# A change to a kernel

A Trainium2 kernel in raw Bass. Each change is traced through the code before it is run; then its result is given, and at the end why.

## The inputs

From the reference program:

~~~python
kernel_name = 'mk_adj_resnorm_d4_adj_r2_9172c1'
~~~

The reference program's inputs, by name, type and shape:

~~~text
x: float32 [4096, 128]
adj: float32 [4096, 4096]
L0_gnn_kernel: float32 [128, 128]
L0_gnn_bias: float32 [128]
L0_gnn_beta: float32 [4096]
L1_gnn_W1: float32 [128, 20]
L1_gnn_b1: float32 [20]
L1_gnn_W2: float32 [20, 20]
L1_gnn_b2: float32 [20]
L1_gnn_W3: float32 [20, 128]
L1_gnn_b3: float32 [128]
L2_gnn_W: float32 [128, 128]
L2_gnn_b: float32 [128]
L3_gnn_W_l: float32 [128, 128]
L3_gnn_W_r: float32 [128, 128]
L3_gnn_W_h: float32 [128, 128]
L3_gnn_W_g: float32 [128, 128]
L3_gnn_gamma: float32 [1]
~~~

## The kernel

This version passes the check below. Parts that the changes do not touch are left out, as marked.

~~~python
from contextlib import ExitStack
import numpy as np
from collections import namedtuple
import concourse.bass as bass
from concourse import mybir
F32 = mybir.dt.float32
F32R = mybir.dt.float32r
ALU = mybir.AluOpType
ACT = mybir.ActivationFunctionType
AX_X = mybir.AxisListType.X
P = 128
N = 4096
D = 128
H = 20
HA = H + 1
NB = N // P
CB = 4
CW = CB * P
NC = NB // CB
GB = 2
NG = NB // GB
TW = GB * CW
NSWEEP = 6
NARROW = (1, 2, 3)
FLAT = (0, 1, 2, 3)
S4, S5 = 4, 5
RAW = 8
HL = 4
XP = 4
EPS = 1e-5
SQRT_GUARD = 1e-8
GQ = N // CW
KP = NB // 2
PW = 2 * CW
NT = GQ * KP
SUB_AT = 18
# ... lines 37 to 43 stand in the diff
    "h1": (1, 2), "dinv0": (0,), "deg": (0,), "inv": (0,), "dg2": (0,), "t1": (0, 3, 4),
    "resid": (0, 3), "b3": (3,), "lb": (3,), "bst": (0, 3, 4), "agg": (0, 3, 4), "var": (0, 3, 4), "std": (0, 3, 4),
    "rc": (0, 3, 4), "rstd": (0, 3, 4), "norm": (0, 3, 4), "xt": (0, 3), "ht": (5,), "uw": (0, 1, 2),
    "vw": (3,), "xfin": (5,), "mm1": range(6), "rr": (0,), "mm2": (1, 2), "tx": (0, 3), "mu": (0, 3),
}
def summed(s):
    return "t1" if s == 4 else "resid"
def done(stage, s, r):
    return r + (1 + NC * sum(q < s for q in STAGES[stage]))
ORDER = (tuple(range(NC)), tuple(reversed(range(NC))), tuple(range(NC)), tuple(reversed(range(NC))))
AHEAD = (1, 2, 2)
LATE = (0, 1, 2, 3)
FILL = {4: (4, 5), 5: (5,)}
KEPT = tuple((c, c + 1) if c + 1 < NC else (c, c - 1) for c in range(NC))
Item = namedtuple("Item", "d h kept fused seq")
def row(s, r):
    return ORDER[s][r] if s in FLAT else r
def joined(s, c, d):
    return s < len(AHEAD) and used(s, c, d) and ORDER[s].index(c) - ORDER[s].index(d) >= AHEAD[s]
# ... lines 63 to 66 left out
def order_of(s, c):
# ... lines 68 to 70 left out
    if s == 0:
# ... lines 72 to 76 left out
        last = [c - 1]
    else:
        last = [d for d in (c + 1, c - 1, c) if d in mine and d in KEPT[c]]
        if s == 1:
            mine.reverse()
    mine = [d for d in mine if d not in last] + last
# ... lines 83 to 120 left out
def sums_through(c, n):
    return sum(len(PLAIN[q]) - 1 for q in range(c)) + max(PLAIN[c].index(n), 1)
def split_no_0(c, n):
    return SPLIT_LIST.index((c, n))
STORES = [(s, r) for s in FLAT for r in range(NC) if any(i.fused for i in ITEMS[s, r])]
def row_end(s, r):
    return [(q, t) for q, t in sorted(ITEMS) if q == 0 or ITEMS[q, t][-1].kept].index((s, r)) + 1
def stored(s, c):
    return STORES.index((s, ORDER[s].index(c))) + 1 if (s, ORDER[s].index(c)) in STORES else 0
def same_bank(s, r):
    return max((n + 1 for n, (q, t) in enumerate(STORES) if (q, t) < (s, r) and t % 2 == r % 2), default=0)
def build(nc, adj_s, x_dram, beta_in, ident_in, comb_in, w, out):
    with ExitStack() as ctx:
        def sb(name, shape, dt=F32, on=ctx):
            return on.enter_context(nc.sbuf_tensor(name, shape, dt))
# ... lines 136 to 141 left out
        w1 = sb("w1", [P, H])
        w2 = sb("w2", [H, H])
        w3 = sb("w3", [P, D])
        w_l2 = sb("w_l2", [P, D])
        w_q, w_k, w_h, w_g = (sb(n, [P, D]) for n in ("w_q", "w_k", "w_h", "w_g"))
        bias0 = sb("bias0", [P, D])
        bias3, bias_l2 = sb("bias3", [P, D]), sb("bias_l2", [P, D])
        b1, b2 = sb("b1", [H, 1]), sb("b2", [H, 1])
        gamma = sb("gamma", [P, 1])
        beta = sb("beta", [P, NB])
        dinv = sb("dinv", [P, NB])
        sq, deg, inv, dg2 = (sb(n, [P, CB]) for n in ("sq", "deg", "inv", "dg2"))
        stats = sb("stats", [P, CB, 6])
        mv = sb("mv", [P, CB, 2])
        ve, std, rstd, nmr = (sb(n, [P, CB]) for n in ("ve", "std", "rstd", "nmr"))
# ... lines 157 to 165 stand in the diff
        o_s = sb("o_s", [P, CW])
        o_s_rest = sb("o_s_rest", [P, NB * HA - CW])
        with ExitStack() as narrow:
            kept_x = sb("kept_x", [P, 4, TW], F32, narrow)
        with ExitStack() as early:
            t0_hi = sb("t0_hi", [P, HL, TW], F32R, early)
        xf = sb("xf", [P, NB * D])
        with ExitStack() as swp:
            with ExitStack() as narrow:
                kept_s = sb("kept_s", [P, 4, TW], F32, narrow)
            st_hi = sb("st_hi", [P, NB * D], F32R, swp)
            with ExitStack() as narrow:
                kept_l = sb("kept_l", [P, 4, TW], F32, narrow)
            st_lo = sb("st_lo", [P, NB * D], F32R, swp)
            raw = sb("raw", [P, RAW, TW], F32, swp)
            with ExitStack() as narrow:
# ... lines 182 to 184 left out
            with ExitStack() as narrow:
                kept_e = sb("kept_e", [P, 4, TW], F32, narrow)
            with ExitStack() as early:
                x_hi = sb("x_hi", [P, NB * D], F32R, early)
            st5_hi = sb("st5_hi", [P, NB * D], F32R, swp)
            with ExitStack() as early:
                x_lo = sb("x_lo", [P, NB * D], F32R, early)
            with ExitStack() as narrow:
                kept_late = sb("kept_late", [P, 4, TW], F32, narrow)
            st5_lo = sb("st5_lo", [P, NB * D], F32R, swp)
            sums = sb("sums", [P, NC, CW], F32, swp)
            at = sb("at", [P, CW], F32, swp)
            xb = sb("xb", [P, CW], F32, swp)
            xt = sb("xt", [P, CW], F32, swp)
            xs = sb("xs", [P, CW], F32, swp)
            bx = sb("bx", [P, CW], F32, swp)
            rsum = sb("rsum", [P, TW], F32, swp)
# ... lines 202 to 210 stand in the diff
                ring = sb("ring", [P, RING, PW], F32, plain)
            ring_lo = sb("ring_lo", [P, RING, PW], F32R, att)
            bt = sb("bt", [P, CW], F32, att)
            q_hi = sb("q_hi", [P, 2, CW], F32R, att)
            q_lo = sb("q_lo", [P, 2, CW], F32R, att)
            k0_hi = sb("k0_hi", [P, CW], F32R, att)
            k0_lo = sb("k0_lo", [P, CW], F32R, att)
            m4, lrec, lg = (sb(n, [P, CB], F32, att) for n in ("m4", "lrec", "lg"))
            stats_a = sb("stats_a", [P, CB, 6], F32, att)
            ve_a, std_a, rstd_a, nmr_a = (sb(n, [P, NB], F32, att) for n in ("ve_a", "std_a", "rstd_a", "nmr_a"))
        h_b = rsum[:, 0:NB * H]
        row_folded = sums[:, 0, :]
        row_picker = comb[:, H:HA]
        w_t = bx
        w_qk, w_hg = k0, w_l2
        acc01 = ctx.enter_context(nc.psum_tensor("acc01", [P, PW], F32))
        acc = [acc01[:, 0:CW], acc01[:, CW:PW]]
        rs01 = ctx.enter_context(nc.psum_tensor("rs01", [P, PW], F32))
        e0, e1 = bank("e0"), bank("e1")
        e23 = ctx.enter_context(nc.psum_tensor("e23", [P, PW], F32))
        e2, e3 = e23[:, 0:CW], e23[:, CW:PW]
        ahead = [rs01[:, 0:CW], rs01[:, CW:PW]]
# ... lines 233 to 237 left out
        const_in, memset_done, out_done = sem("const_in"), sem("memset_done"), sem("out_done")
# ... lines 239 to 249 left out
        (wt_mm, wt_done, wt_mean, wt_scaled, wt_centred, qk_mm, qk_done, q_mm, q_hi_done,
         q_lo_done, k_hi_done, k_lo_done, v1_done, vh_done, vl_done, s_mm, s_copied, s_maxed,
         folded, mt_mm, m4_done, diag_done, row_mm, subbed, exped, ph_done, pl_done, pv_mm,
         bt_done, out_mm, lrec_done, lg_done, o1_done, o2_done, sa_done, mva_done, fin_ve,
         fin_std, fin_rc, fin_nmr, fin_x, fin_xa, l_mm) = (sem(n) for n in (
            "wt_mm wt_done wt_mean wt_scaled wt_centred qk_mm qk_done q_mm q_hi_done "
            "q_lo_done k_hi_done k_lo_done v1_done vh_done vl_done s_mm s_copied s_maxed "
            "folded mt_mm m4_done diag_done row_mm subbed exped ph_done pl_done pv_mm "
            "bt_done out_mm lrec_done lg_done o1_done o2_done sa_done mva_done fin_ve "
            "fin_std fin_rc fin_nmr fin_x fin_xa l_mm").split())
        def cols(t, c, width=CW):
            return t[:, c * width:(c + 1) * width] if isinstance(c, int) else t[:, bass.ds(c * width, width)]
# ... lines 262 to 298 left out
        def wait_slot(sp, s, c, g):
            if s == S4 and first(c) and g < RAW:
                sp.wait_ge(pe_tile, ring_through(T_WIDE - RAW + g))
            else:
                sp.wait_ge(lo_done, lo_no(s, c, g) - (RAW - 1))
        def wait_ring(sp, seq):
# ... lines 305 to 307 left out
            for c in range(NC):
                for n, i in enumerate(ITEMS[0, c]):
                    if i.seq == t:
                        if i.fused:
                            sp.wait_ge(pe_tile, JOINT_AT[c, n])
                            return
                        if (c, n) in SPLIT_LIST:
                            sp.wait_ge(lo_done, split_no_0(c, n) + 1)
                        else:
                            sp.wait_ge(pe_tile, SPLIT_AT[c, n])
                        sp.wait_ge(sum_done, sums_through(c, n))
                        return
            sp.wait_ge(pe_tile, ring_through(t))
# ... lines 321 to 325 left out
        def kept_tile(c, d, h):
            n = 2 * KEPT[c].index(d) + h
# ... lines 328 to 335 left out
                eng.wait_ge(raw_in[i.seq % RAW], 16 * (i.seq // RAW + 1))
            elif s == 0:
                eng.wait_ge(res_in, 64 * (c - len(LATE) + 1))
            elif s == 1 and c in LATE:
                eng.wait_ge(late_in[c], 64)
        def group(t, g):
            return t[:, g * GB * D:(g + 1) * GB * D]
        def block_of(t, b):
            return t[:, b * D:(b + 1) * D]
        def ticks(tick):
            for t in range(NT + LAG):
                tick(t)
        def slot(n):
            return ring[:, n % RING, :]
        def key_block(b):
# ... lines 351 to 360 stand in the diff
        TURNED = {r: [q for q in range(NC) if (q + 1 if q > 3 else q + 2) == r] for r in range(NC)}
        S4_PREPARED = {0: 2, 1: 1, 14: 0}
        LN_PARTS = ((0, NB - CB), (NB - CB, NB))
        ACT_FIRST, DVE_FIRST, ACT_SECOND = (0, 6), (6, 20), (20, NB - CB)
        DVE_LAST, ACT_LAST = (NB - CB, NB - 2), (NB - 2, NB)
        RESULT = (ACT_FIRST + ("fin_xa", 1), DVE_FIRST + ("fin_x", 1), ACT_SECOND + ("fin_xa", 2),
                  DVE_LAST + ("fin_x", 2), ACT_LAST + ("fin_xa", 3))
        def score_bank(t):
            return (rs01, e23, acc01)[t % 3] if t < KP - 1 else (e23, rs01)[t % 2]
        def same_bank_earlier(t):
            if t < 3:
                return None
            return t - 3 if t <= KP else t - 2
        def query_bank(i):
            return free_banks[(i - 1) % 2]
# ... lines 376 to 388 left out
        def h_blocks(s, c):
            if s == 2:
                return blocks(cols(h_b, c, CB * H))
            return blocks(cols(h_a, c, CB * HA))[:, :, 0:H]
        def alone(eng):
            eng.sem_inc(past_wait, 1)
        def wait_h(eng, s, d):
            eng.wait_ge(S["uw"], done("uw", s, ORDER[s].index(d)))
        block = ctx.enter_context(nc.Block())
        @block.sync
        def _(sp):
# ... lines 400 to 403 left out
            def load_kept(c):
                if c > len(LATE):
                    sp.wait_ge(res_in, 64 * (c - len(LATE)))
                for d in KEPT[c]:
                    for h in range(2):
                        sp.dma_start(kept_tile(c, d, h), tile(c, 2 * d + h)).then_inc(res_in, 16)
            def load_late():
                sp.wait_ge(pe_acc, NC)
                for c in reversed(LATE):
                    for d in KEPT[c]:
                        for h in range(2):
                            sp.dma_start(kept_tile(c, d, h), tile(c, 2 * d + h)).then_inc(late_in[c], 16)
            def flat(s, r):
# ... lines 417 to 419 left out
                for n, i in enumerate(ITEMS[s, r]):
                    g = 2 * i.d + i.h
                    if s == 0 and c == 0 and n % (NG // XP) == 0:
                        part_no = g * XP // NG
                        sp.dma_start(cols(x, part_no, NB * D // XP),
                                     cols(x_dram, part_no, NB * D // XP)).then_inc(x_in[part_no], 16)
                    if i.kept:
                        continue
                    if i.seq == first_of_1 + RAW:
                        load_late()
                    wait_ring(sp, i.seq)
                    sp.dma_start(raw[:, i.seq % RAW, :], tile(c, g)).then_inc(raw_in[i.seq % RAW], 16)
            first_of_1 = min(i.seq for r in range(NC) for i in ITEMS[1, r] if not i.kept)
            def step(s, c, par):
                if s in FLAT:
                    flat(s, c)
                    return
                for g in range(NG):
                    wait_slot(sp, s, c, g)
                    k = slot_no(s, c, g)
                    sp.dma_start(raw[:, k, :], tile(c, group_no(s, c, g))).then_inc(raw_in[k], 16)
# ... lines 441 to 447 stand in the diff
            pool.wait_ge(first_in, 16 * len(consts_first))
            pool.wait_ge(x_in[0], 16)
            def keep_old_x(s, c):
                if s == 5:
                    if first(c):
                        pool.wait_ge(S[summed(4)], done(summed(4), 4, NC - 1))
                    else:
                        pool.wait_ge(S["xfin"], done("xfin", 5, c) - 1)
                        pool.wait_ge(S["mm1"], done("mm1", 5, c) - 1)
                    pool.wait_ge(S["norm"], done("norm", 4, NC - 1))
                else:
                    if not (s == 0 and first(c)):
                        pool.wait_ge(S[summed(s)], done(summed(s), s, c) - 1)
                    if s in (3, 4) and first(c):
                        pool.wait_ge(S["norm"], done("norm", {3: 0, 4: 3}[s], NC - 1))
# ... lines 463 to 465 left out
                if s == 0:
                    nc.gpsimd.tensor_tensor(blocks(xb[:, :]), blocks(cols(x, c)), over_blocks(bias0[:, :]),
                                            ALU.add).then_inc(S["xb"], 1)
                else:
                    nc.gpsimd.tensor_copy(xb[:, :], cols(x, row(s, c))).then_inc(S["xb"], 1)
            def first_row(c):
                for n in range(NG):
# ... lines 473 to 477 left out
                    if n == 5:
# ... lines 479 to 481 left out
                        nc.gpsimd.tensor_tensor(blocks(bx[:, :]), blocks(cols(x, c)), spread(cols(beta, c, CB)),
                                                ALU.mult).then_inc(S["bx"], 1)
            def step(s, c, par):
                if s == 0:
                    first_row(c)
                    return
                ps, pc = before(s, c)
                if ps in STAGES["xb"]:
                    keep_old_x(ps, pc)
            chunks(pool, step)
            keep_old_x(5, NC - 1)
            def add_one(j):
                part = cols(x, j, 2 * CW)
                nc.gpsimd.tensor_tensor(blocks(part, NC), blocks(part, NC),
                                        ones_f[:, :].unsqueeze(1).broadcast_to([P, NC, D]),
                                        ALU.add).then_inc(v1_done, 1)
# ... lines 498 to 511 stand in the diff
            def stationary_hi(d):
                act.wait_ge(S["vw"], done("vw", 3, ORDER[3].index(d)))
                nc.scalar.activation(cols(st_hi, d), cols(v, d), ACT.Copy).then_inc(st_hi_done, 1)
            def stationary5_hi(d):
                act.wait_ge(S["norm"], done("norm", 4, d))
                nc.scalar.activation(cols(st5_hi, d), cols(x, d), ACT.Copy).then_inc(st5_hi_done, 1)
            def evacuate(s, c, par):
                if s in NARROW:
                    return
                if s == 0:
                    act.wait_ge(pe_acc, c + 1)
                else:
                    act.wait_ge(pe_tile, tile_no(s, c, NG - 1) + 1)
                if not (s == 0 and first(c)):
                    act.wait_ge(S["mm1"], done("mm1", s, c) - 1)
                nc.scalar.activation(at[:, :], acc[par][:, :], ACT.Copy).then_inc(S["at"], 1)
            def store_ahead(s, r):
# ... lines 529 to 533 left out
                nc.scalar.activation(sums[:, row(s, r), :], ahead[r % 2], ACT.Copy).then_inc(sums_done, 1)
            def second(s, c):
# ... lines 536 to 542 left out
                elif s == 5:
                    act.wait_ge(S["mm1"], done("mm1", s, c))
                    nc.scalar.activation(cols(v, c), e2[:, :], ACT.Copy).then_inc(S["ht"], 1)
# ... lines 546 to 549 left out
            def normalise(s, c):
                if s in STAGES["norm"]:
                    act.wait_ge(S["rstd"], done("rstd", s, c))
                    here = cols(x, row(s, c))
                    for b in range(CB):
                        i = nc.scalar.activation(block_of(here, b), block_of(xs, b), ACT.Identity,
                                                 bias=nmr[:, b:b + 1], scale=rstd[:, b:b + 1])
                    i.then_inc(S["norm"], 1)
            def transposed(s, c):
                if s in STAGES["xt"]:
# ... lines 560 to 562 left out
                    nc.scalar.activation(xt[:, :], e2[:, :], ACT.Copy).then_inc(S["xt"], 1)
            def next_h(s, c):
                if s in STAGES["uw"]:
# ... lines 566 to 569 left out
                    nc.scalar.activation(h_blocks(s + 1, row(s, c)), blocks(e3[:, 0:CB * H]),
                                         ACT.Copy).then_inc(S["uw"], 1)
            def operand_hi(part):
                act.wait_ge(x_in[part], 16)
                nc.scalar.activation(cols(x_hi, part, NB * D // XP), cols(x, part, NB * D // XP),
                                     ACT.Copy).then_inc(x_hi_done, 1)
            def first_row(c):
                for n, i in enumerate(ITEMS[0, c]):
                    if c == 0 and n % (NG // XP) == 0:
                        operand_hi(n * XP // NG)
                    if n in SPLIT_0[c]:
# ... lines 581 to 584 left out
                        nc.scalar.activation(t0_hi[:, u % HL, :], tile_of(0, c, i), ACT.Copy).then_inc(hi_done, 1)
# ... lines 586 to 627 left out
            def step(s, c, par):
# ... lines 629 to 635 left out
                for g in range(NG):
# ... lines 637 to 646 left out
                    nc.scalar.activation(t_hi[:, g % HL, :], raw[:, k, :], ACT.Copy).then_inc(hi_done, 1)
# ... lines 648 to 659 left out
                if s == 5 and first(c):
                    act.wait_ge(wt_mm, 1)
                    nc.scalar.activation(w_t[:, 0:3 * D], e1[:, 0:3 * D], ACT.Copy).then_inc(wt_done, 1)
                if s == 5 and isinstance(c, int) and c == 1:
                    act.wait_ge(qk_mm, 1)
                    nc.scalar.activation(w_qk[:, :], e1[:, 0:D], ACT.Copy)
                    nc.scalar.activation(w_hg[:, :], e1[:, D:2 * D], ACT.Copy).then_inc(qk_done, 1)
                    nc.scalar.activation(k0_hi[:, :], cols(v, 0), ACT.Copy).then_inc(k_hi_done, 1)
                    query_hi(0)
            def keys_hi(c):
                act.wait_ge(S["ht"], done("ht", 5, c))
                nc.scalar.activation(cols(k_hi, c - 1), cols(v, c), ACT.Copy).then_inc(k_hi_done, 1)
            def query_hi(i):
                act.wait_ge(q_mm, i + 1)
                nc.scalar.activation(q_hi[:, i % 2, :], query_bank(i)[:, :], ACT.Copy).then_inc(q_hi_done, 1)
            for dst, src in consts_first:
                nc.scalar.dma_start(dst[:, :], src).then_inc(first_in, 16)
            chunks(act, step)
            evacuate(5, NC - 1, 1)
            def values_hi(j):
                k = SPLIT[j]
                act.wait_ge(v1_done, 2 * k * D // (2 * CW) + 1)
                nc.scalar.activation(v_hi[:, j, :], x[:, 2 * k * D:2 * (k + 1) * D], ACT.Copy).then_inc(vh_done, 1)
# ... lines 683 to 694 stand in the diff
                    act.wait_ge(pv_mm, t - RING + 1)
                nc.scalar.activation(slot(t), score_bank(t)[:, :], ACT.Copy).then_inc(s_copied, 1)
            def evacuate_weighted(i):
                act.wait_ge(pv_mm, (i + 1) * KP)
                if i > 0:
                    act.wait_ge(out_mm, i)
                nc.scalar.activation(bt[:, :], acc[i % 2][:, :], ACT.Copy).then_inc(bt_done, 1)
            def last_deviation(part):
                a, b = LN_PARTS[part]
                act.wait_ge(fin_ve, part + 1)
                nc.scalar.activation(std_a[:, a:b], ve_a[:, a:b], ACT.Sqrt).then_inc(fin_std, 1)
# ... lines 706 to 712 stand in the diff
                i, after = ends(t)
                if 0 <= t - EXP_AT < NT:
                    exponent(t - EXP_AT)
                if t < NT:
                    copy_scores(t)
                if t == 0:
                    second(5, NC - 1)
                if t == 2:
                    keys_hi(NC - 1)
                if i is not None and after == 1:
                    evacuate_weighted(i)
                if t < NT - KP and t % KP == KP - 6:
                    query_hi(t // KP + 1)
                if 11 <= t < 11 + NSPLIT:
                    values_hi(t - 11)
# ... lines 728 to 730 left out
            evacuate_weighted(GQ - 1)
# ... lines 732 to 735 left out
        def _(dve):
# ... lines 737 to 759 left out
            def operand_lo(part):
                dve.wait_ge(x_hi_done, part + 1)
                nc.vector.tensor_tensor(cols(x_lo, part, NB * D // XP), cols(x, part, NB * D // XP),
                                        cols(x_hi, part, NB * D // XP).bitcast(F32), ALU.subtract).then_inc(x_lo_done, 1)
# ... lines 764 to 768 left out
            def first_row(c):
                for n in range(NG):
# ... lines 771 to 774 left out
                    if n in PLAIN[c][1:]:
                        row_sum(c, PLAIN[c].index(n))
# ... lines 777 to 787 left out
            def stationary_lo(d):
                dve.wait_ge(st_hi_done, ORDER[3].index(d) + 1)
                nc.vector.tensor_tensor(cols(st_lo, d), cols(v, d), cols(st_hi, d).bitcast(F32),
                                        ALU.subtract).then_inc(st_lo_done, 1)
            def stationary5_lo(d):
                dve.wait_ge(st5_hi_done, d + 1)
                nc.vector.tensor_tensor(cols(st5_lo, d), cols(x, d), cols(st5_hi, d).bitcast(F32),
# ... lines 795 to 809 left out
            def degrees(s, c):
# ... lines 811 to 813 left out
                nc.vector.tensor_tensor(deg[:, :], e1[:, 0:CB], cols(beta, c, CB), ALU.add).then_inc(S["deg"], 1)
# ... lines 815 to 818 left out
                nc.vector.reciprocal(cols(dinv, c, CB), dg2[:, :]).then_inc(S["dinv0"], 1)
            def residual_1(s, c):
                if s in STAGES["t1"]:
# ... lines 822 to 836 left out
                    else:
                        dve.wait_ge(S["xb"], done("xb", s, c))
                        scale = cols(dinv, c, CB)
                        for b in range(CB):
                            i = nc.vector.scalar_tensor_tensor(
                                out=block_of(xs, b), in0=block_of(e0, b), scalar=scale[:, b:b + 1],
                                in1=block_of(xb, b), op0=ALU.mult, op1=ALU.add)
                        i.then_inc(S["t1"], 1)
            def residual_2(s, c):
# ... lines 846 to 853 left out
                elif s == 5:
                    dve.wait_ge(S["mm1"], done("mm1", s, c))
                    dve.wait_ge(S["xb"], done("xb", s, c))
                    nc.vector.tensor_tensor(cols(xf, c), e0[:, :], xb[:, :], ALU.add).then_inc(S["xfin"], 1)
            def statistics(s, c):
                if s in STAGES["bst"]:
                    dve.wait_ge(S[summed(s)], done(summed(s), s, c))
                    for b in range(CB):
                        i = nc.vector.bn_stats(stats[:, b, :], block_of(xs, b))
# ... lines 863 to 877 left out
            def laplacian_h(r):
                dve.wait_ge(S["mu"], done("mu", 3, r))
                c = row(3, r)
                here = blocks(cols(v, c))
                nc.vector.tensor_tensor(here, blocks(e3[:, :]), over_blocks(bias_l2[:, :]), ALU.add).then_inc(S["lb"], 1)
                dve.wait_ge(S["lb"], done("lb", 3, r))
                nc.vector.tensor_tensor(here, here, spread(cols(dinv, c, CB)), ALU.mult).then_inc(S["vw"], 1)
# ... lines 885 to 907 left out
            def step(s, c, par):
# ... lines 909 to 943 left out
                if s == 5 and isinstance(c, int) and c == 1:
                    dve.wait_ge(k_hi_done, 1)
                    nc.vector.tensor_tensor(k0_lo[:, :], cols(v, 0), k0_hi[:, :].bitcast(F32),
                                            ALU.subtract).then_inc(k_lo_done, 1)
                    query_lo(0)
            def keys_lo(c):
                dve.wait_ge(k_hi_done, c + 1)
                nc.vector.tensor_tensor(cols(k_lo, c - 1), cols(v, c), cols(k_hi, c - 1).bitcast(F32),
                                        ALU.subtract).then_inc(k_lo_done, 1)
            def centre_weights():
                dve.wait_ge(wt_done, 1)
                nc.vector.reduce_sum(w_mean[:, :], w_t[:, 2 * D:3 * D], AX_X).then_inc(wt_mean, 1)
                dve.wait_ge(wt_mean, 1)
                nc.vector.tensor_scalar(w_mean[:, :], w_mean[:, :], 1.0 / D, None, ALU.mult).then_inc(wt_scaled, 1)
                dve.wait_ge(wt_scaled, 1)
                nc.vector.tensor_tensor(w_t[:, 2 * D:3 * D], w_t[:, 2 * D:3 * D],
                                        w_mean[:, 0:1].broadcast_to([P, D]), ALU.subtract).then_inc(wt_centred, 1)
            def query_lo(i):
                dve.wait_ge(q_hi_done, i + 1)
                nc.vector.tensor_tensor(q_lo[:, i % 2, :], query_bank(i)[:, :], q_hi[:, i % 2, :].bitcast(F32),
                                        ALU.subtract).then_inc(q_lo_done, 1)
            chunks(dve, step)
# ... lines 966 to 972 stand in the diff
                dve.wait_ge(s_copied, t + 1)
                if k == 0:
                    dve.wait_ge(folded, i)
                    nc.vector.tensor_copy(peak[:, :], score_bank(t)[:, :]).then_inc(s_maxed, 1)
                else:
                    dve.wait_ge(s_maxed, t)
                    nc.vector.tensor_tensor(peak[:, :], score_bank(t)[:, :], peak[:, :], ALU.max).then_inc(s_maxed, 1)
                if k == KP - 1:
                    dve.wait_ge(s_maxed, t + 1)
                    if i > 0:
                        dve.wait_ge(mt_mm, i)
                    nc.vector.tensor_tensor(folded_peak[:, :], peak[:, 0:CW], peak[:, CW:PW],
                                            ALU.max).then_inc(folded, 1)
            def diagonal(i):
                dve.wait_ge(mt_mm, i + 1)
# ... lines 988 to 990 left out
            def subtract(n):
                i, k = divmod(n, KP)
# ... lines 993 to 995 left out
                part = blocks(slot(n), 2)
# ... lines 997 to 1002 left out
            def finish_add(i):
# ... lines 1004 to 1008 left out
                nc.vector.tensor_tensor(cols(xf, i), o_s[:, :], cols(xf, i), ALU.add).then_inc(o2_done, 1)
            def finish_stats(i):
                dve.wait_ge(o2_done, i + 1)
                for b in range(CB):
                    n = nc.vector.bn_stats(stats_a[:, b, :], block_of(xf, i * CB + b))
# ... lines 1014 to 1016 left out
                    k = 2 * (i * CB + b)
                    n = nc.vector.bn_aggr(mv_all[:, k:k + 2], stats_a[:, b, :])
                n.then_inc(mva_done, 1)
            mva = mv_all[:, :].rearrange("p (b t) -> p b t", t=2)
            def last_variance(part):
                a, b = LN_PARTS[part]
                dve.wait_ge(mva_done, b // CB)
                nc.vector.tensor_scalar(ve_a[:, a:b], mva[:, a:b, 1], EPS, None, ALU.add).then_inc(fin_ve, 1)
            def last_scales(part):
                a, b = LN_PARTS[part]
                dve.wait_ge(fin_std, part + 1)
                nc.vector.reciprocal(rstd_a[:, a:b], std_a[:, a:b]).then_inc(fin_rc, 1)
                dve.wait_ge(fin_rc, part + 1)
                nc.vector.scalar_tensor_tensor(out=nmr_a[:, a:b], in0=mva[:, a:b, 0], scalar=-1.0,
                                               in1=rstd_a[:, a:b], op0=ALU.mult, op1=ALU.mult).then_inc(fin_nmr, 1)
# ... lines 1032 to 1048 stand in the diff
                    keys_lo(NC - 1)
                if t < NT - KP and t % KP == KP - 6:
                    query_lo(t // KP + 1)
                if 12 <= t < 12 + NSPLIT:
                    values_lo(t - 12)
                later = 7 if i == GQ - 2 else 0
                if i is not None and after == 2 + later:
                    finish_sums(i)
                if i is not None and after == 3 + later:
                    finish_add(i)
                if i is not None and after == 4 + later:
                    finish_stats(i)
            ticks(tick)
            last_variance(0)
            last_scales(0)
            last_norm(*DVE_FIRST)
            finish_sums(GQ - 1)
            finish_add(GQ - 1)
            finish_stats(GQ - 1)
# ... lines 1068 to 1071 left out
        def _(pe):
            pe.wait_ge(memset_done, 4)
            mm = nc.tensor.matmul
            def epilogue_1(s, c, par):
                pe.wait_ge(S["at"], done("at", s, c))
                if s == 0:
# ... lines 1078 to 1080 left out
                    for b in range(CB):
                        mm(e0[:, b * D:(b + 1) * D], block_of(at, b), k0[:, :], start=True, stop=True)
                    if stored(0, c):
                        pe.wait_ge(sums_done, stored(0, c))
                    for b in range(CB):
                        i = mm(e1[:, b:b + 1], block_of(row_folded, b), ones_f[:, 0:1], start=True,
                               stop=not stored(0, c))
                        if stored(0, c):
                            i = mm(e1[:, b:b + 1], block_of(sums[:, c, :], b), row_picker, start=False, stop=True)
                elif s in (1, 2):
                    i = mm(e2[:, :], comb[:, :], at[:, :], start=True, stop=True)
                elif s == 3:
                    for b in range(CB):
                        i = mm(block_of(e0, b), block_of(at, b), w3[:, :], start=True, stop=True)
                else:
# ... lines 1096 to 1101 left out
                    for b in range(CB):
                        i = mm(e0[:, b * D:(b + 1) * D], block_of(at, b), ident[:, :], is_transpose=True,
                               start=True, stop=True)
                    if s == 5:
# ... lines 1106 to 1108 left out
                        for b in range(CB):
                            i = mm(e2[:, b * D:(b + 1) * D], block_of(xb, b), ident[:, :], is_transpose=True,
                                   start=True, stop=True)
                i.then_inc(S["mm1"], 1)
            def epilogue_2(s, c):
                if s in (1, 2):
                    pe.wait_ge(S["h1"], done("h1", s, c))
                    pe.wait_ge(S["uw"], done("uw", s, c) - 1)
                    for b in range(CB):
                        i = mm(e3[:, b * H:(b + 1) * H], xt[0:H, b * P:(b + 1) * P],
                               w2[:, :] if s == 1 else ident[0:H, 0:H], start=True, stop=True)
                    i.then_inc(S["mm2"], 1)
            def epilogue_3(s, c):
                if s in (0, 3):
                    pe.wait_ge(S["norm"], done("norm", s, c))
                    here = cols(x, row(s, c))
                    for b in range(CB):
                        i = mm(e2[:, b * D:(b + 1) * D], block_of(here, b), ident[:, :], is_transpose=True,
                               start=True, stop=True)
                    i.then_inc(S["tx"], 1)
            def epilogue_4(s, c):
                if s in (0, 3):
# ... lines 1131 to 1139 left out
                    for b in range(CB):
                        i = mm(e3[:, b * wide:(b + 1) * wide], block_of(xt, b), rhs[:, :], start=True, stop=True)
                    i.then_inc(S["mu"], 1)
            def turn_weights():
                for n, t in enumerate((w_q, w_k, w_h)):
                    i = mm(block_of(e1, n), t[:, :], ident[:, :], is_transpose=True, start=True, stop=True)
                i.then_inc(wt_mm, 1)
            def fold_weights():
                pe.wait_ge(wt_centred, 1)
                mm(block_of(e1, 0), block_of(w_t, 0), block_of(w_t, 1), start=True, stop=True)
                mm(block_of(e1, 1), block_of(w_t, 2), w_g[:, :], start=True, stop=True).then_inc(qk_mm, 1)
            def query(i):
# ... lines 1152 to 1158 left out
                mm(query_bank(i)[:, :], w_qk[:, :], cols(v, i), start=True, stop=True).then_inc(q_mm, 1)
            def first_sweep(c, par):
# ... lines 1161 to 1165 left out
                for n, i in enumerate(items):
# ... lines 1167 to 1169 left out
                    if n in SPLIT_0[c]:
# ... lines 1171 to 1175 left out
                        for b, m in blocks_of:
                            mm(a[:, :], block_of(x_hi, b), hi[:, m], start=(n == 0 and m.start == 0), stop=False)
                            mm(a[:, :], block_of(x_lo, b), hi[:, m], start=False, stop=False)
                        pe.wait_ge(lo_done, u + 1)
                        for b, m in blocks_of:
                            k = mm(a[:, :], block_of(x_hi, b), lo[:, m], start=False, stop=False)
                    else:
                        wait_tile(pe, 0, c, i)
                        for b, m in blocks_of:
                            k = mm(a[:, :], block_of(x, b), tile_of(0, c, i)[:, m],
                                   start=(n == 0 and m.start == 0), stop=False)
                    k.then_inc(pe_tile, 1)
                    if i.fused and i.h == 1:
# ... lines 1189 to 1191 left out
                        for b in range(CB):
                            t = tile_of(0, c, items[n - 1 + b // GB])
                            k = mm(f[32 * b:32 * b + HA, :], cols(h_a, i.d * CB + b, HA),
# ... lines 1195 to 1207 left out
                for n in range(CB):
                    m = mm(block_of(a, n), block_of(bx, n), ident[:, :], start=False, stop=(n == CB - 1))
                m.then_inc(pe_acc, 1)
            def fill(n):
# ... lines 1212 to 1217 left out
                for d in FILL[c]:
                    wait_h(pe, 0, d)
                    for b in range(CB):
                        t = kept_tile(c, d, b // GB)
                        m = mm(o[32 * b:32 * b + H, :], h_block(1, d * CB + b),
# ... lines 1223 to 1251 left out
            def products(s, r, n):
# ... lines 1253 to 1263 left out
                for j in range(GB):
                    b, k = i.d * CB + i.h * GB + j, 32 * (2 * i.h + j)
                    m = mm(a[k:k + H, :], h_block(s, b), t[:, j * CW:(j + 1) * CW],
                           start=(i.d == items[0].d), stop=(i.d == items[-1].d))
                if i.fused:
                    for j in range(GB):
                        b, k = i.d * CB + i.h * GB + j, 32 * (2 * (1 - i.h) + j)
                        m = mm(f[k:k + H, :], h_block(s + 1, b), t[:, j * CW:(j + 1) * CW],
# ... lines 1272 to 1306 left out
            def wide_sweep(s, c, par):
# ... lines 1308 to 1312 left out
                for g in range(NG):
                    k, gg = g % HL, group_no(s, c, g)
                    hi, lo = t_hi[:, k, :], t_lo[:, k, :]
                    if first(c) and g % 2 == 0:
                        if s == S4:
                            pe.wait_ge(st_lo_done, ORDER[3].index(gg // 2) + 1)
# ... lines 1319 to 1321 left out
                    for j in range(GB):
                        b, m = gg * GB + j, slice(j * CW, (j + 1) * CW)
                        mm(a[:, :], block_of(st_h, b), hi[:, m], start=(g == 0 and j == 0), stop=False)
                        mm(a[:, :], block_of(st_l, b), hi[:, m], start=False, stop=False)
                    pe.wait_ge(lo_done, lo_no(s, c, g) + 1)
                    for j in range(GB):
                        b, m = gg * GB + j, slice(j * CW, (j + 1) * CW)
                        i = mm(a[:, :], block_of(st_h, b), lo[:, m], start=False,
# ... lines 1330 to 1345 left out
            def scores(t):
                i, k = divmod(t, KP)
# ... lines 1348 to 1359 left out
                for u in range(2):
                    o = score_bank(t)[:, u * CW:(u + 1) * CW]
                    kh, kl = key_block(2 * k + u)
                    mm(o, kh, qh, start=True, stop=False)
                    mm(o, kh, ql, start=False, stop=False)
                    n = mm(o, kl, qh, start=False, stop=True)
                n.then_inc(s_mm, 1)
            def transpose_peak(i):
                pe.wait_ge(folded, i + 1)
                for b in range(CB):
                    n = mm(block_of(free_banks[i % 2], b), block_of(folded_peak, b), ident[:, :],
                           is_transpose=True, start=True, stop=True)
                n.then_inc(mt_mm, 1)
            def peak_row(i):
                pe.wait_ge(m4_done, i + 1)
                for b in range(CB):
                    n = mm(block_of(free_banks[i % 2], b), m4[:, b:b + 1].broadcast_to([P, P]), ident[:, :],
                           is_transpose=True, start=True, stop=True)
                n.then_inc(row_mm, 1)
            def weighted(n):
                i, k = divmod(n, KP)
                pe.wait_ge(exped, n + 1)
                if i == 0 and k % 4 == 0:
                    pe.wait_ge(v1_done, k // 4 + 1)
# ... lines 1384 to 1398 stand in the diff
                               start=False, stop=(k == KP - 1 and u == 1))
                    r.then_inc(pv_mm, 1)
                    return
                for u in range(2):
                    b = 2 * k + u
                    r = mm(o, block_of(x, b), slot(n)[:, u * CW:(u + 1) * CW], start=(b == 0), stop=(b == NB - 1))
                r.then_inc(pv_mm, 1)
            def out_proj(i):
                pe.wait_ge(bt_done, i + 1)
                for b in range(CB):
                    n = mm(acc[i % 2][:, b:b + 1], block_of(bt, b), ones_d[:, 0:1], start=True, stop=True)
                n.then_inc(l_mm, 1)
                for b in range(CB):
                    n = mm(block_of(free_banks[i % 2], b), block_of(bt, b), w_hg[:, :], start=True, stop=True)
                n.then_inc(out_mm, 1)
            def tick(t):
                i, after = ends(t)
                if t < NT:
# ... lines 1417 to 1428 stand in the diff
                    query(t // KP + 1)
            ticks(tick)
            out_proj(GQ - 1)
INPUTS = ["beta", "L0_gnn_kernel", "L0_gnn_bias", "L1_gnn_W1", "L1_gnn_b1", "L1_gnn_W2", "L1_gnn_b2", "L1_gnn_b3",
          "L2_gnn_W", "L2_gnn_b", "L3_gnn_W_l", "L3_gnn_W_r", "L3_gnn_W_h", "L3_gnn_W_g",
          "L3_gnn_gamma"]
def kernel(**inputs):
    import concourse.bacc as bacc
    from concourse.bass_utils import run_bass_kernel_spmd
    nc = bacc.Bacc("TRN2", target_bir_lowering=False, num_devices=1, dynamic_dma_scratch_size=4096)
    adj = np.asarray(inputs["adj"]).reshape(P, NC, CB, P, NG, GB).transpose(1, 4, 3, 5, 2, 0)
    arrays = {
        "adj_s": np.ascontiguousarray(adj).reshape(NC * NG, P, TW),
        "x": np.ascontiguousarray(inputs["x"]).reshape(P, NB * D),
        "beta": np.ascontiguousarray(inputs["L0_gnn_beta"]).reshape(P, NB),
# ... lines 1444 to 1453 left out
    out = nc.dram_tensor("out", (P, NB * D), F32, kind="ExternalOutput").ap()
# ... lines 1455 to 1457 left out
~~~

## The check

Each version is built for the chip and then run in the instruction-level simulator with its race detector on. The run must end, and the outputs must be finite and agree with the reference within bounds. A version can fail by a data race, a semaphore race, a deadlock, NaN or inf, wrong values, a read of memory that it has not written, or a refusal by the build. The simulator fills memory that was never written with NaN and refuses most reads of bytes that still belong to an earlier tile.

## Change 1, to the kernel above

~~~diff
--- before.py
+++ after.py
@@ -37,7 +37,10 @@
 EXP_AT = 19
 LAG = 21
 RING = 22
-SPLIT = tuple(range(1, KP, 2))
+SPLIT = tuple(k for k in range(KP) if k % 4)
+HALF = tuple(range(1, KP, 2))
+SPLIT_PAIRS = [n for n in range(NT) if n % KP in (SPLIT if n // KP < GQ - 2 else HALF)]
+NPH = 3
 NSPLIT = len(SPLIT)
 STAGES = {
     "xb": (0, 3, 4, 5), "bx": (0,), "at": range(6), "sq": (0,),
@@ -157,9 +160,13 @@
         mv_all = sb("mv_all", [P, NB * 2])
         w_mean = sb("w_mean", [P, 1])
         ones_d = sb("ones_d", [P, 1])
+        with ExitStack() as last:
+            x_lo_v = sb("x_lo_v", [P, NB * D], F32R, last)
         x = sb("x", [P, NB * D])
         with ExitStack() as narrow:
             kept_v = sb("kept_v", [P, 4, TW], F32, narrow)
+        with ExitStack() as last:
+            v_lo_more = sb("v_lo_more", [P, KP // 4, 2 * D], F32R, last)
         v = sb("v", [P, NB * D])
         with ExitStack() as narrow:
             h_a = sb("h_a", [P, NB * HA], F32, narrow)
@@ -202,9 +209,8 @@
         with ExitStack() as att:
             k_hi = sb("k_hi", [P, N - CW], F32R, att)
             k_lo = sb("k_lo", [P, N - CW], F32R, att)
-            p_hi = sb("p_hi", [P, 2, PW], F32R, att)
+            p_hi = sb("p_hi", [P, NPH, PW], F32R, att)
             v_hi = sb("v_hi", [P, NSPLIT, 2 * D], F32R, att)
-            v_lo = sb("v_lo", [P, NSPLIT, 2 * D], F32R, att)
             peak = sb("peak", [P, PW], F32, att)
             folded_peak = sb("folded_peak", [P, CW], F32, att)
             with ExitStack() as plain:
@@ -351,10 +357,10 @@
             if b < CB:
                 return block_of(k0_hi, b), block_of(k0_lo, b)
             return block_of(k_hi, b - CB), block_of(k_lo, b - CB)
+        def value_lo(k):
+            return v_lo_more[:, k // 4, :] if k % 2 == 0 else cols(x_lo_v, k, 2 * D)
         def split_no(n):
-            return n // KP * NSPLIT + SPLIT.index(n % KP)
-        def split_pair(m):
-            return m // NSPLIT * KP + SPLIT[m % NSPLIT]
+            return SPLIT_PAIRS.index(n)
         def ends(t):
             i, r = divmod(t - (KP - 1) - LAG, KP)
             return i if 0 <= i < GQ else None, r
@@ -441,7 +447,7 @@
             chunks(sp, step)
             for a, b, by, count in RESULT:
                 sp.wait_ge({"fin_x": fin_x, "fin_xa": fin_xa}[by], count)
-                sp.dma_start(out[:, a * D:b * D], v[:, a * D:b * D]).then_inc(out_done, 16)
+                sp.dma_start(out[:, a * D:b * D], xf[:, a * D:b * D]).then_inc(out_done, 16)
             sp.wait_ge(out_done, 16 * len(RESULT))
         @block.gpsimd
         def _(pool):
@@ -498,14 +504,14 @@
             def weights_lo(n):
                 m = split_no(n)
                 pool.wait_ge(ph_done, m + 1)
-                nc.gpsimd.tensor_tensor(ring_lo[:, n % RING, :], slot(n), p_hi[:, m % 2, :].bitcast(F32),
+                nc.gpsimd.tensor_tensor(ring_lo[:, n % RING, :], slot(n), p_hi[:, m % NPH, :].bitcast(F32),
                                         ALU.subtract).then_inc(pl_done, 1)
             pool.wait_ge(pe_tile, tile_no(S5, NC - 1, NG - 1) + 1)
             pool.wait_ge(S["xb"], done("xb", 5, NC - 1))
             for j in range(NC // 2):
                 add_one(j)
             for n in range(NT):
-                if n % KP in SPLIT:
+                if n in SPLIT_PAIRS:
                     weights_lo(n)
         @block.scalar
         def _(act):
@@ -683,12 +689,12 @@
             def exponent(n):
                 act.wait_ge(subbed, n + 1)
                 nc.scalar.activation(slot(n), slot(n), ACT.Exp).then_inc(exped, 1)
-                if n % KP in SPLIT:
+                if n in SPLIT_PAIRS:
                     m = split_no(n)
                     act.wait_ge(exped, n + 1)
-                    if m > 1:
-                        act.wait_ge(pv_mm, split_pair(m - 2) + 1)
-                    nc.scalar.activation(p_hi[:, m % 2, :], slot(n), ACT.Copy).then_inc(ph_done, 1)
+                    if m >= NPH:
+                        act.wait_ge(pv_mm, SPLIT_PAIRS[m - NPH] + 1)
+                    nc.scalar.activation(p_hi[:, m % NPH, :], slot(n), ACT.Copy).then_inc(ph_done, 1)
             def copy_scores(t):
                 act.wait_ge(s_mm, t + 1)
                 if t >= RING:
@@ -706,7 +712,7 @@
             def last_norm(part, a, b):
                 act.wait_ge(fin_nmr, part + 1)
                 for n in range(a, b):
-                    i = nc.scalar.activation(block_of(v, n), block_of(xf, n), ACT.Identity,
+                    i = nc.scalar.activation(block_of(xf, n), block_of(xf, n), ACT.Identity,
                                              bias=nmr_a[:, n:n + 1], scale=rstd_a[:, n:n + 1])
                 i.then_inc(fin_xa, 1)
             def tick(t):
@@ -966,7 +972,9 @@
             def values_lo(j):
                 k = SPLIT[j]
                 dve.wait_ge(vh_done, j + 1)
-                nc.vector.tensor_tensor(v_lo[:, j, :], x[:, 2 * k * D:2 * (k + 1) * D],
+                if k % 2 == 0:
+                    dve.wait_ge(q_mm, 2)
+                nc.vector.tensor_tensor(value_lo(k), x[:, 2 * k * D:2 * (k + 1) * D],
                                         v_hi[:, j, :].bitcast(F32), ALU.subtract).then_inc(vl_done, 1)
             def maximum(t):
                 i, k = divmod(t, KP)
@@ -1032,17 +1040,17 @@
                 dve.wait_ge(fin_nmr, part + 1)
             def last_norm(a, b):
                 for n in range(a, b):
-                    i = nc.vector.tensor_scalar(block_of(v, n), block_of(xf, n), rstd_a[:, n:n + 1],
+                    i = nc.vector.tensor_scalar(block_of(xf, n), block_of(xf, n), rstd_a[:, n:n + 1],
                                                 nmr_a[:, n:n + 1], ALU.mult, ALU.add)
                 i.then_inc(fin_x, 1)
             def tick(t):
                 i, after = ends(t)
                 if 0 <= t - SUB_AT < NT:
                     subtract(t - SUB_AT)
+                if t < NT:
+                    maximum(t)
                 if t % KP == 0 and 0 < t <= NT:
                     diagonal(t // KP - 1)
-                if t < NT:
-                    maximum(t)
                 if t == 1:
                     residual_2(5, NC - 1)
                 if t == 4:
@@ -1384,15 +1392,15 @@
                 if k == 0 and i > 1:
                     pe.wait_ge(lrec_done, i - 1)
                 o = acc[i % 2][:, :]
-                if k in SPLIT:
+                if n in SPLIT_PAIRS:
                     j, m = SPLIT.index(k), split_no(n)
                     if i == 0:
                         pe.wait_ge(vl_done, j + 1)
                     pe.wait_ge(ph_done, m + 1)
                     for u in range(2):
-                        vh, ph = block_of(v_hi[:, j, :], u), p_hi[:, m % 2, u * CW:(u + 1) * CW]
+                        vh, ph = block_of(v_hi[:, j, :], u), p_hi[:, m % NPH, u * CW:(u + 1) * CW]
                         mm(o, vh, ph, start=(k == 0 and u == 0), stop=False)
-                        mm(o, block_of(v_lo[:, j, :], u), ph, start=False, stop=False)
+                        mm(o, block_of(value_lo(k), u), ph, start=False, stop=False)
                     pe.wait_ge(pl_done, m + 1)
                     for u in range(2):
                         r = mm(o, block_of(v_hi[:, j, :], u), ring_lo[:, n % RING, u * CW:(u + 1) * CW],
@@ -1417,12 +1425,12 @@
                     scores(t)
                 if t == 0:
                     epilogue_1(5, NC - 1, 1)
+                if 0 <= t - LAG < NT:
+                    weighted(t - LAG)
                 if t % KP == 0 and 0 < t <= NT:
                     transpose_peak(t // KP - 1)
                 if t % KP == 1 and 1 < t <= NT + 1:
                     peak_row(t // KP - 1)
-                if 0 <= t - LAG < NT:
-                    weighted(t - LAG)
                 if i is not None and after == 2:
                     out_proj(i)
                 if t < NT - KP and t % KP == KP - 6:
~~~

### Trace

1. Hunks in order.
 - Constants: `SPLIT` becomes k in 0..15 with k % 4 != 0 (12 entries, so NSPLIT 8 → 12). `HALF` is the old odd list, `SPLIT_PAIRS` lists split tiles n, `NPH = 3`.
 - SBUF: `x_lo_v` is opened and closed before `x`, and `v_lo_more` before `v`.
 - Attention buffers: `p_hi` gets 3 slots, `v_hi` grows with NSPLIT, `v_lo` is gone.
 - Helpers: `value_lo(k)`; `split_no` by list index; `split_pair` removed.
 - Output DMA reads `xf`, and both `last_norm` functions write `xf` in place.
 - Pool, ACT and PE use `n in SPLIT_PAIRS` and `m % NPH`; ACT's `pv_mm` wait is rewritten.
 - `values_lo` writes `value_lo(k)` with a new `q_mm` wait for even k.
 - DVE tick: `maximum` before `diagonal`. PE tick: `weighted` before `transpose_peak` and `peak_row`.

2. Index counts. Tiles 0..95 (i < 6) give 12 splits each, 72; i = 6, 7 give 8 each, 16; total 88. All of `HALF` lies in `SPLIT`, so `SPLIT.index(k)` never fails. k = 0 is never split and k = 15 always is, so `start` comes from the plain branch (`b == 0`) and `stop` from `k == KP - 1 and u == 1`. Each accumulation group has one start and one stop.

3. Space. `p_hi` grows 4 KiB (one PW slot), `v_hi` grows from 8 to 12 KiB, and `v_lo` gives back 8 KiB: net zero, so `peak`, `ring` and later buffers keep their offsets. `x_lo_v` (16 KiB) is released before `x` (16 KiB) and `v_lo_more` (4 × 256 × 4 B = 4 KiB) before `v` (16 KiB), so neither raises the peak. The space question closes.

4. The alias `x_lo_v` on `x`. Both are `[P, 4096]` of 4 bytes at the same stack position, so `cols(x_lo_v, k, 2 * D)` is exactly `x[:, 2kD:2(k+1)D]`. `values_lo` for odd k therefore overwrites the value pair in place, element for element. Does anything still need the full value of an odd pair? Plain `weighted` reads `block_of(x, b)` with b = 2k + u: for i < 6 only k = 0, 4, 8, 12, and for i ≥ 6 only even k. Odd pairs are never read plain.
 Earlier accesses: Pool's `add_one` is ordered by `v1_done`, on which `values_hi(j)` waits for k // 4 + 1 (k = 15: 4, the last part). ACT's read is ordered by `dve.wait_ge(vh_done, j + 1)`. Pool's `keep_old_x(5, NC - 1)` precedes `add_one` and its `xb` is waited for. Sweep 5 readers precede because Pool waits for the last `pe_tile`. In place is safe.

5. The even pairs. k = 2, 6, 10, 14 give k // 4 = 0, 1, 2, 3: four distinct slots, and `x` stays intact for them, as plain tiles 98, 102 and so on need. `v_lo_more` covers `v` columns 0..1023, that is chunks 0 and 1. Who still reads these? `query(0)` and `query(1)` on PE read `cols(v, 0)` and `cols(v, 1)`; `q_mm >= 2` covers both. `query(2)` onward reads columns from 1024. ACT's `k0_hi` and `keys_hi(1)` reads are covered because DVE's own low halves waited for `k_hi_done` earlier. DVE's reads for `k0_lo` and `keys_lo(1)` raise `k_lo_done`, PE's scores wait for those counts before `query(1)`, and DVE's own `q_mm` wait brings the order back to it.
 Can the wait hang? k = 2 is j = 1, DVE tick 13. `query(1)` is on PE at tick 10, and DVE's `query_lo(1)` at tick 10 already needed `q_hi_done >= 2`, which ACT raises after `q_mm >= 2`. It is satisfied on arrival.

6. First reads of the low halves. `values_lo` runs at DVE ticks 12..23 and `values_hi` at ACT ticks 11..22. `weighted(1)` is PE tick 22 and waits `vl_done >= 1`; `weighted(15)` is tick 36 and waits 12. For i > 0 the PE has already passed these waits in order. The operand is an F32R tensor written by DVE as F32R, legal like the old `v_lo`.

7. New overlap of `v_hi` and `p_hi` with sweep buffers. `k_hi` and `k_lo` take 28 KiB, so `p_hi` is 28–40 and `v_hi` 40–52, within the former 28–52 range. Old users of those bytes are the sweep's stationary and `raw` tiles. `values_hi` follows `v1_done`, which follows Pool's wait on the last S5 `pe_tile`, whose PE work waited for `lo_done`. `p_hi` is written from ACT tick 20, later on the same queue. Closed.

8. The three-slot `p_hi`. Splits run 1, 2, 3, 5, 6, 7, 9: m = 3 is n = 5 and waits `pv_mm >= 2`, i.e. `weighted(1)`. Middle: n = 17 waits for 13. At the switch, n = 97 waits for 93, n = 99 for 94, n = 101 for 95; last, n = 127 waits for 121. `pv_mm` rises once per tile. `weighted` also waits `pl_done >= m + 1`, so Pool's read of the slot is finished too. The smallest distance is 4: `exponent(n)` is ACT tick n + 19, `weighted(n - 4)` PE tick n + 17, needing ACT only through tick n + 15. No cycle.

9. `ring_lo`. It takes the place of `ring` after `plain` closes, so Pool's subtraction is in place over slot n, after `ph_done` and hence after `exped`. ACT rewrites that slot in `copy_scores(n + 22)` after `pv_mm >= n + 1`. More tiles split does not alter this.

10. DVE order swap. At t = 16, `maximum(16)` waits `s_copied >= 17` and `folded >= 1`. ACT raises the first after `scores(16)`, which PE issues at the top of tick 16. `diagonal(0)` then waits `mt_mm >= 1` from the end of PE tick 16. `maximum` writes `peak`, which the diagonal's visible input (the transposed PSUM bank) does not include. `folded >= i` protects the earlier fold. Lines 988–990 are left out, but they follow the same `mt_mm` wait.

11. PE order swap. Tick 32: `scores(32)`, `weighted(11)`, `transpose_peak(1)`. `weighted(11)` needs ACT tick 30, DVE tick 29 and Pool; none needs `mt_mm` 2. Tick 33: `weighted(12)` needs DVE tick 30, before `diagonal(1)` at tick 32. `peak_row(1)` then serves `subtract(16)` at DVE tick 34. Last: tick 128 runs `weighted(107)` and transpose 7, tick 129 `weighted(108)` and row 7, inside 149 ticks.
 Banks: `weighted` writes `acc`, the peak work `free_banks`. `transpose_peak(i)` relies on `folded >= i + 1`, raised by DVE after `query_lo(i + 1)` at tick 16i + 10 (for i = 7, which has no such query, after `finish_add(5)` at tick 119), so that bank's readers are finished. `weighted` with k = 0 falls at t % 16 = 5, away from the swap. No deadlock or collision opens.

12. Output in `xf`. Blocks 0..27 are normalised after `fin_nmr >= 1`, which follows `fin_ve`, `mva_done >= 7` and all their `bn_stats`. `finish_add(7)` touches blocks 28..31 only, normalised after part 2. ACT and DVE ranges are disjoint, and each DMA waits for its `fin_x` or `fin_xa` count. The exact in-place form is elementwise; the Trainium skill's VectorE page warns about partial overlap in two-port mode, and here source and destination coincide. `v` is no longer written at the end.

13. Values. Each split tile still sums hi·hi, lo·hi and hi·lo products, the same decomposition as before applied to more tiles, so the error should stay of the same kind.

14. Weighing: no fault was met. The riskiest new access is `values_lo` writing over `x` and `v`. The odd pairs close by `vh_done` and by the absence of plain odd reads; the even pairs close by `dve.wait_ge(q_mm, 2)`. Remaining doubt lies in left-out lines and in the accuracy margin. The forecast is a pass.

Verdict before the run: it passes the check (chance of passing: 87 in 100).

### Result

The version passed the check.

## Why change 1 passed

A near version read memory that it had not written, or went out of bounds:

~~~text
RuntimeError: Attempt to read data for sbuf tensor x (id: 40) accessed memory that's potentially conflicting with
  - x_lo_v (line 138, 
~~~

From that version to this one:

~~~diff
--- before.py
+++ after.py
@@ -166,4 +166,6 @@
         with ExitStack() as narrow:
             kept_v = sb("kept_v", [P, 4, TW], F32, narrow)
+        with ExitStack() as last:
+            v_lo_more = sb("v_lo_more", [P, KP // 4, 2 * D], F32R, last)
         v = sb("v", [P, NB * D])
         with ExitStack() as narrow:
@@ -356,4 +358,6 @@
                 return block_of(k0_hi, b), block_of(k0_lo, b)
             return block_of(k_hi, b - CB), block_of(k_lo, b - CB)
+        def value_lo(k):
+            return v_lo_more[:, k // 4, :] if k % 2 == 0 else cols(x_lo_v, k, 2 * D)
         def split_no(n):
             return SPLIT_PAIRS.index(n)
@@ -444,5 +448,5 @@
             for a, b, by, count in RESULT:
                 sp.wait_ge({"fin_x": fin_x, "fin_xa": fin_xa}[by], count)
-                sp.dma_start(out[:, a * D:b * D], v[:, a * D:b * D]).then_inc(out_done, 16)
+                sp.dma_start(out[:, a * D:b * D], xf[:, a * D:b * D]).then_inc(out_done, 16)
             sp.wait_ge(out_done, 16 * len(RESULT))
         @block.gpsimd
@@ -709,5 +713,5 @@
                 act.wait_ge(fin_nmr, part + 1)
                 for n in range(a, b):
-                    i = nc.scalar.activation(block_of(v, n), block_of(xf, n), ACT.Identity,
+                    i = nc.scalar.activation(block_of(xf, n), block_of(xf, n), ACT.Identity,
                                              bias=nmr_a[:, n:n + 1], scale=rstd_a[:, n:n + 1])
                 i.then_inc(fin_xa, 1)
@@ -969,5 +973,7 @@
                 k = SPLIT[j]
                 dve.wait_ge(vh_done, j + 1)
-                nc.vector.tensor_tensor(cols(x_lo_v, k, 2 * D), x[:, 2 * k * D:2 * (k + 1) * D],
+                if k % 2 == 0:
+                    dve.wait_ge(q_mm, 2)
+                nc.vector.tensor_tensor(value_lo(k), x[:, 2 * k * D:2 * (k + 1) * D],
                                         v_hi[:, j, :].bitcast(F32), ALU.subtract).then_inc(vl_done, 1)
             def maximum(t):
@@ -1035,5 +1041,5 @@
             def last_norm(a, b):
                 for n in range(a, b):
-                    i = nc.vector.tensor_scalar(block_of(v, n), block_of(xf, n), rstd_a[:, n:n + 1],
+                    i = nc.vector.tensor_scalar(block_of(xf, n), block_of(xf, n), rstd_a[:, n:n + 1],
                                                 nmr_a[:, n:n + 1], ALU.mult, ALU.add)
                 i.then_inc(fin_x, 1)
@@ -1395,5 +1401,5 @@
                         vh, ph = block_of(v_hi[:, j, :], u), p_hi[:, m % NPH, u * CW:(u + 1) * CW]
                         mm(o, vh, ph, start=(k == 0 and u == 0), stop=False)
-                        mm(o, block_of(x_lo_v, 2 * k + u), ph, start=False, stop=False)
+                        mm(o, block_of(value_lo(k), u), ph, start=False, stop=False)
                     pe.wait_ge(pl_done, m + 1)
                     for u in range(2):
~~~

The place most easily broken is the low half of the even split pairs. `SPLIT` now holds k = 2, 6, 10, 14, but `HALF` leaves them out, so in the last two query chunks the plain branch of `weighted` still reads them in full: `mm(o, block_of(x, b), slot(n)...)`. `x_lo_v` occupies the bytes of `x`, so the low half of an even pair must lie elsewhere. `value_lo` sends k % 2 == 0 to `v_lo_more[:, k // 4, :]`, four distinct slots, and leaves only odd k in place; odd pairs are split in every chunk and never read plain.

The near version wrote `cols(x_lo_v, k, 2 * D)` for every k. Its message names a read of `x` conflicting with `x_lo_v`; the reading instruction is not printed, but the plain branch at k = 2 of chunk 6 (n = 98) is the likely one. The rule, that most reads under the old name of bytes rewritten under another tensor's name are refused, comes from the message and the stated check.

The new home overlays the first 1024 columns of `v`. `dve.wait_ge(q_mm, 2)` follows `query(0)` and `query(1)`, the PE readers of those chunks. Since `last_norm` now writes `xf` and the DMA reads `xf`, `v` is not reused for the result.

The trace in hindsight. Steps 4 and 5 decided it: odd pairs are overwritten because no plain tile reads them, and even pairs go to `v_lo_more` because tiles such as 98 and 102 still need `x`. The recount holds: 88 split tiles, net zero in the attention buffers, `q_mm` at 2 before k = 2. 

Step 7 left `kept_l`, which shares the place of `st_lo`, out of its list of old users of the `p_hi` and `v_hi` bytes, step 10 leaned on omitted lines in `diagonal`, and step 11 took `free_banks` as apart from `acc` without its definition. The pass settles these for the simulator only, along with the accuracy doubt of step 14; no chip run is shown.

To carry over. When a derived value is stored over its source under an aliasing tensor, list every later read of the source by index, including branches that use the source only in the last trips, and give those indices separate storage.
